# A change to a kernel

A Trainium2 kernel in raw Bass. Each change is traced through the code before it is run; then its result is given, and at the end why.

## The inputs

The reference program's inputs, by name, type and shape:

~~~text
L0_attn_x: float32 [4, 1024, 256]
L0_attn_Wq: float32 [256, 256]
L0_attn_Wk: float32 [256, 256]
L0_attn_Wv: float32 [256, 256]
L0_attn_Wf1: float32 [256, 32]
L0_attn_Wf2: float32 [32, 256]
L0_attn_Wbeta: float32 [256, 8]
L0_attn_Wog1: float32 [256, 32]
L0_attn_Wog2: float32 [32, 256]
L0_attn_norm_w: float32 [256]
L0_attn_Wo: float32 [256, 256]
L0_ffn_w1: float32 [8, 1024, 256]
L0_ffn_w2: float32 [8, 256, 512]
L0_ffn_router_w: float32 [8, 256]
~~~

## The kernel

This version passes the check below. Parts that the changes do not touch are left out, as marked.

~~~python
import numpy as np
from contextlib import ExitStack
import concourse.bass as bass
from concourse import mybir
F32 = mybir.dt.float32
I32 = mybir.dt.int32
U32 = mybir.dt.uint32
ALU = mybir.AluOpType
ACT = mybir.ActivationFunctionType
AX = mybir.AxisListType
P = 128
BATCH, SEQ, DIM = 4, 1024, 256
TOKENS = BATCH * SEQ
KCH = DIM // P
EXPERTS, INNER, TOPK = 8, 512, 2
TILES = TOKENS // P
ICH = INNER // P
LN_EPS = 1e-5
SLOTS = TOKENS * TOPK // P + EXPERTS - 1
PAIRS = SLOTS // 2
assert SLOTS == 2 * PAIRS + 1
SPARE_TILES = EXPERTS - 1
READY = 4
ROOM = TOKENS + P
XS_SPARE = EXPERTS * ROOM
XS_ROWS = XS_SPARE + SPARE_TILES * P
XW = DIM + 4
SUM_ROWS = TOKENS + (EXPERTS + SPARE_TILES) * P
GROUPS = 4
GT = TOKENS // P // GROUPS
HEADS, HD = 8, 32
HQ = P // HD
CHAINS = (HEADS // HQ) * BATCH
RANK = 32
EPS = 1e-6
CT = 16
SUB = 2 * CT
UN = 16
PT = CT * UN
PASSES = SEQ // PT
GS = CT + 1
LEVELS = (8, 4, 2, 1)
LW, RW = 16, 24
LOW, PAIR = 3, 2
FE = 12 * CT // 2
# ... lines 46 to 57 left out
        def _(sp):
            for x in runs[0::3]:
                sp.sem_clear(x)
        @block.scalar
        def _(act):
            for x in runs[1::3]:
                act.sem_clear(x)
        @block.vector
        def _(dve):
            for x in runs[2::3]:
                dve.sem_clear(x)
def ffn_constants():
# ... lines 70 to 73 left out
    e = np.arange(EXPERTS)
    row = np.concatenate([
        (e[None, :] < e[:, None]).ravel(),
        e, e * ROOM,
        np.arange(TOKENS // P) * P, np.arange(SLOTS),
# ... lines 79 to 84 stand in the diff
def refine(dve, link, root, var, tmp):
    link(dve.tensor_tensor(tmp[:, :], root[:, :], root[:, :], ALU.mult))
# ... lines 87 to 97 stand in the diff
            sb(n, [P, GT, EXPERTS]) for n in ("prob", "rank", "both", "slot", "pick"))
        self.tmax, self.tsum = sb("tmax", [P, GT]), sb("tsum", [P, GT])
        self.beats, self.ties = sb("beats", [P, GT * 64]), sb("ties", [P, GT * 64])
        self.sel, self.upto = sb("sel", [P, TOPK, GT, EXPERTS]), sb("upto", [P, EXPERTS, GT])
        self.slot_f, self.wtop = sb("slot_f", [P, TOPK, GT]), sb("wtop", [P, TOPK, GT])
        self.p_t, self.p_g, self.p_c = banks[0:2], banks[2:4], banks[4:6]
        (self.s_stat, self.s_var, self.s_ln, self.s_std, self.s_xn, self.s_tr, self.s_xt, self.s_gate, self.s_sub, self.s_exp,
         self.s_both, self.s_cnt, self.s_rows, self.s_own) = (
            sem("r_" + n) for n in "stat var ln std xn tr xt gate sub exp both cnt rows own".split())
# ... lines 107 to 114 left out
    def lasting(sb, cst):
        return {"lower": sb("lower", [P, P]), "ones": sb("ones", [P, P]), "row": sb("row", [P, cst["row"].shape[1]]),
                "part": sb("part", [P, 1 + GT]), "next": sb("next", [P, EXPERTS])}
# ... lines 118 to 192 left out
        before = r.p_c[0][:, 0:GT * EXPERTS].rearrange("p (i e) -> p i e", e=EXPERTS)
# ... lines 194 to 222 left out
    def gate_tensor(self, pe, g):
        r, b = self, g % len(self.rows)
        def gate(i):
# ... lines 226 to 243 left out
    def count_tensor(self, pe, g):
        r = self
        pe.wait_ge(r.s_both, g + 1)
        if g > 0:
            pe.wait_ge(r.s_rows, g)
# ... lines 249 to 269 stand in the diff
        cnt, ntile, tend, room = (tb(n, [P, EXPERTS]) for n in ("cnt", "ntile", "tend", "room"))
        done, tile_f = tb("done", [P, SLOTS, EXPERTS]), tb("tile_f", [P, SLOTS])
        def link(ins):
            r.link(dve, ins)
        dve.tensor_copy(t.tail[:, :], r.next[0:1, :]).then_inc(t.s_tail, 1)
# ... lines 275 to 282 left out
        link(dve.tensor_reduce(t.tab_f[:, :], done[:, :, :], AX.X, ALU.add))
        dve.tensor_scalar(t.tab_f[:, :], t.tab_f[:, :], float(EXPERTS - 1), None, ALU.min)
        link(dve.tensor_tensor(done[:, :, :], done[:, :, :], room[:, :].unsqueeze(1).to_broadcast(big), ALU.mult))
        link(dve.tensor_reduce(tile_f[:, :], done[:, :, :], AX.X, ALU.add))
        link(dve.tensor_tensor(tile_f[:, :], tile_f[:, :], r.COUNT, ALU.add))
# ... lines 288 to 301 stand in the diff
        def sb(name, shape, dt=F32, at=ctx):
            return at.enter_context(nc.sbuf_tensor(f"{tag}_{name}", shape, dt))
        def sem(name):
            sems.append(ctx.enter_context(nc.semaphore(f"{tag}_{name}")))
            return sems[-1]
        psum = [ctx.enter_context(nc.psum_tensor(f"{tag}_bank{i}", [P, 512], F32)) for i in range(8)]
        ident, rw = sb("ident", [P, P]), sb("rw", [P, KCH, EXPERTS])
        wts = Weights(sb, sem)
        table = Table(sb, sem)
        with ExitStack() as rctx:
            def rb(name, shape, dt=F32):
                return sb(name, shape, dt, rctx)
# ... lines 314 to 322 stand in the diff
                    for g in range(GROUPS):
                        for b in range(BATCH):
                            sp.dma_start(x[g][:, 2 * b:2 * b + 2, :], x_in[b * SEQ + g * PT:b * SEQ + (g + 1) * PT, :].rearrange("(i p) d -> p i d", p=P)).then_inc(s_x[g], 16)
                        if g == 0:
                            sp.dma_start(ident[:, :], a["ident"]).then_inc(s_cst, 16)
                            sp.dma_start(rw[:, :, :], a["rwt"]).then_inc(s_cst, 16)
                            Routing.load(sp, lasting, a, s_cst)
                    for g in range(GROUPS):
# ... lines 331 to 340 stand in the diff
                def _(dve):
                    dve.wait_ge(s_cst, 16 * 6)
                    r.link(dve, Routing.start(dve, lasting))
                    for g in range(GROUPS + 1):
                        if g < GROUPS:
                            dve.wait_ge(s_x[g], 16 * BATCH)
                            for i in range(GT):
                                r.stats_vector(dve, x[g], i)
                            r.moments_vector(dve, g)
                        if g > 0:
                            r.logits_vector(dve, g - 1)
                        if g < GROUPS:
                            r.norm_vector(dve, g, x[g])
                        if g > 0:
                            r.choose_vector(dve, g - 1)
                    table.vector(dve, r, rb)
                @block.scalar
                def _(act):
                    act.preload_act_table_set("natural_log_exp_and_others")
                    for g in range(GROUPS + 1):
                        if g < GROUPS:
                            r.std_scalar(act, g)
                        if g > 0:
                            r.choose_scalar(act, g - 1)
                        if g < GROUPS:
                            r.turn_scalar(act, g)
                @block.tensor
                def _(pe):
                    pe.wait_ge(s_cst, 16 * 6)
                    for g in range(GROUPS + 1):
                        if g > 0:
                            r.count_tensor(pe, g - 1)
                        if g < GROUPS:
# ... lines 374 to 386 stand in the diff
def ffn_second(nc, tag, a, table, x2, out, xs, pool_sems):
    with ExitStack() as ctx:
        sems = []
        def sb(name, shape, dt=F32, at=ctx):
            return at.enter_context(nc.sbuf_tensor(f"{tag}_{name}", shape, dt))
        def sem(name):
            sems.append(ctx.enter_context(nc.semaphore(f"{tag}_{name}")))
            return sems[-1]
        psum = [ctx.enter_context(nc.psum_tensor(f"{tag}_bank{i}", [P, 512], F32)) for i in range(8)]
        ident, s_copy = sb("ident", [P, P]), sem("copy")
        def copy_out(sp):
            for g in range(GROUPS):
                rows = slice(g * TOKENS // GROUPS, (g + 1) * TOKENS // GROUPS)
# ... lines 400 to 404 left out
class Weights:
    def __init__(self, sb, sem):
        self.w1, self.w2 = sb("w1", [P, EXPERTS * KCH * 2 * INNER]), sb("w2", [P, EXPERTS * ICH * DIM])
        self.s = sem("w")
    def load(self, sp, a, which):
        for e in which:
            if e > 0:
                sp.wait_ge(self.s, 32 * e)
            sp.dma_start(self.w1[:, e * 2048:(e + 1) * 2048].rearrange("p (k f) -> p k f", k=KCH), a["w1t"][e]).then_inc(self.s, 16)
            sp.dma_start(self.w2[:, e * 1024:(e + 1) * 1024].rearrange("p (k f) -> p k f", k=ICH), a["w2t"][e]).then_inc(self.s, 16)
def token_rows(t, first, count):
    return t[first:first + count * P, :].rearrange("(i p) d -> p i d", p=P)
# ... lines 417 to 439 stand in the diff
            def load(m, b):
                if not early(m):
                    sp.wait_ge(s_xT, m - 1)
                    sp.wait_ge(s_wt, m - 1)
                t = sp.value_load(table.tile[0:1, bass.ds(m, 1)], min_val=0, max_val=XS_SPARE // P + SPARE_TILES - 1)
                sp.dma_start(rows[b][:, :], xs[bass.ds(t * P, P), :]).then_inc(s_in[b], 16)
            sp.dma_start(ident[:, :], a["ident"]).then_inc(s_id, 16)
# ... lines 447 to 464 left out
        def _(pe):
            def turn_rows(m, j, b):
                pe.wait_ge(s_in[b], 16 * j + 16)
                if not early(m):
                    pe.wait_ge(s_xTs, m - 1)
# ... lines 470 to 498 stand in the diff
            def expert(m):
                return pe.value_load(table.expert[0:1, bass.ds(m, 1)], min_val=0, max_val=EXPERTS - 1)
            def step(j, b, last=False):
                m = 2 * j + b
# ... lines 503 to 513 stand in the diff
            turn_rows(0, 0, 0)
            step(0, 0)
            step(0, 1)
            with pe.Fori(1, PAIRS) as j:
# ... lines 518 to 542 stand in the diff
                dve.wait_ge(s_in[b], 16 * j + 16)
                if not early(m):
                    dve.wait_ge(s_ys, m - 1)
                dve.tensor_tensor(first[b][:, :], rows[b][:, DIM + 3:DIM + 4], table.tab_f[:, bass.ds(m, 1)], ALU.is_equal).then_inc(s_first, 1)
                dve.tensor_copy(place_f[b][:, :], rows[b][:, DIM:DIM + 1]).then_inc(s_place, 1)
                dve.wait_ge(s_first, m + 1)
                dve.scalar_tensor_tensor(out=weight[b][:, :], in0=first[b][:, :], scalar=rows[b][:, DIM + 1:DIM + 2], in1=rows[b][:, DIM + 2:DIM + 3],
                                         op0=ALU.mult, op1=ALU.add).then_inc(s_wt, 1)
            def weigh(m, j, b):
                dve.wait_ge(s_y, m + 1)
# ... lines 553 to 556 left out
                dve.wait_ge(s_wt, m + 1)
                dve.tensor_scalar(yout[b][:, :], p_y[b], weight[b][:, 0:1], None, ALU.mult).then_inc(s_ys, 1)
# ... lines 559 to 573 stand in the diff
            for b in range(2):
                step(2 + b, 1, b)
            with dve.Fori(2, PAIRS) as j:
# ... lines 577 to 581 left out
        def _(pool):
            def step(m, j, b):
                pool.wait_ge(s_ys, m + 1)
                if not (isinstance(m, int) and m == 0):
                    pool.wait_ge(s_out[1 - b], 16 * j if b == 0 else 16 * j + 16)
                pool.sem_inc(s_go, 1)
                pool.indirect_dma_start(total, bass.IndirectOffsetOnAxis(ap=place[b][:, 0:1], axis=0), yout[b][:, :], None,
                                        compute_op=ALU.add).then_inc(s_out[b], 16)
            for b in range(2):
                step(b, 0, b)
            with pool.Fori(1, PAIRS) as j:
                for b in range(2):
                    step(2 * j + b, j, b)
            step(SLOTS - 1, PAIRS, 0)
            for b in range(2):
                pool.wait_ge(s_out[b], 16 * (PAIRS + 1 - b))
def attn_constants():
    c = {}
    p = np.arange(P)
    c["headsum"] = (p[:, None] // HD == p[None, :] // HD).astype(np.float32)
    hc = np.zeros((P, HD), np.float32)
    hc[p, p // HD] = 1.0
    c["headcol"] = hc
    sel = np.zeros((HEADS, 2, P), np.float32)
# ... lines 606 to 611 stand in the diff
    with ExitStack() as ctx:
        def last(name, shape, dt=F32):
            return ctx.enter_context(nc.sbuf_tensor(f"at_{name}", shape, dt))
        kept = []
        psum = [ctx.enter_context(nc.psum_tensor(f"at_bank{i}", [P, 512], F32)) for i in range(2)]
        wide = ctx.enter_context(nc.psum_tensor("at_wide", [P, 1024], F32))
        psum += [wide[:, 0:512], wide[:, 512:1024]]
        psum += [ctx.enter_context(nc.psum_tensor(f"at_bank{i}", [P, 512], F32)) for i in range(4, 8)]
        wq, wk, wv, wo = (last(n, [P, KCH, DIM]) for n in ("wq", "wk", "wv", "wo"))
        nw, rw = last("nw", [P, KCH]), last("rw", [P, KCH, EXPERTS])
        wcat = last("wcat", [P, KCH, FG])
        wrank = last("wrank", [P, DIM])
        ident, headsum, headcol = last("ident", [P, P]), last("headsum", [P, P]), last("headcol", [P, HD])
        epsk, eps4 = last("epsk", [P, 1]), last("eps4", [P, 1])
        mask = last("mask", [P, UN * GS])
        lasting = Routing.lasting(last, cst)
        k, v, gt = (last(n, [P, CHAINS, PT]) for n in ("k", "v", "gt"))
        qb = last("qb", [P, 2, CHAINS, PT])
        kb, q = qb[:, 0, :, :], qb[:, 1, :, :]
# ... lines 631 to 636 stand in the diff
        for n in ("w", "init", "stat", "in0", "in1"):
            kept.append(ctx.enter_context(nc.semaphore(f"at_{n}")))
        s_w, s_init, s_stat, *s_x = kept
        begin = ctx.enter_context(ExitStack())
        first_rows = {n: begin.enter_context(nc.sbuf_tensor(f"begin_{n}", [P, BATCH * PT // P, DIM], F32)) for n in ("xa", "ya")}
        first_rows["stats"] = begin.enter_context(nc.sbuf_tensor("begin_stats", [P, BATCH * PT // P, 6], F32))
        with nc.Block() as block:
            @block.sync
            def _(sp):
                for b in range(BATCH):
                    sp.dma_start(first_rows["xa"][:, 2 * b:2 * b + 2, :], token_rows(x1, b * SEQ, PT // P)).then_inc(s_x[b // 2], 16)
                for dst, src in ((wq, "wq"), (wk, "wk"), (wv, "wv"), (wo, "wo"), (wcat, "wcat"), (rw, "rwt")):
                    sp.dma_start(dst[:, :, :], w[src]).then_inc(s_w, 16)
                sp.dma_start(wrank[0:RANK, :], w["wf2"]).then_inc(s_w, 16)
                sp.dma_start(wrank[RANK:2 * RANK, :], w["wog2"]).then_inc(s_w, 16)
                sp.dma_start(wrank[2 * RANK:FG, :], cst["negsel"]).then_inc(s_w, 16)
                sp.dma_start(nw[:, :], w["nw"]).then_inc(s_w, 16)
# ... lines 654 to 659 stand in the diff
                dve.memset(eps4[:, :], 4 * EPS)
                dve.memset(mask[:, :], 1.0).then_inc(s_init, 1)
# ... lines 662 to 667 stand in the diff
                    for i in range(h * BATCH * PT // P // 2, (h + 1) * BATCH * PT // P // 2):
                        dve.bn_stats(stats[:, i, :], xa[:, i, :]).then_inc(s_stat, 1)
                dve.wait_ge(s_w, 16 * 17)
                for c in range(KCH):
                    dve.tensor_scalar(wo[:, c, :], wo[:, c, :], nw[:, c:c + 1], None, ALU.mult)
                Routing.start(dve, lasting)
        env = locals()
        def emission(tag):
            scope, sems = ExitStack(), []
            def sb(name, shape, dt=F32, at=scope):
                return at.enter_context(nc.sbuf_tensor(f"{tag}_{name}", shape, dt))
            def sem(name):
                sems.append(scope.enter_context(nc.semaphore(f"{tag}_{name}")))
# ... lines 681 to 703 stand in the diff
                    between(nc, sb, sem, psum, s, nxt, env, b, routing)
                clear(nc, sems)
        scope, sb, sem, sems = emission("begin")
        with scope:
            between(nc, sb, sem, psum, None, 0, env, {"o": None, "xr": None, **first_rows}, routing)
# ... lines 709 to 717 left out
def between(nc, sb, sem, psum, prev, nxt, env, z, routing):
    (x2, xs, wq, wk, wo, wcat, wrank, ident, headsum, epsk, eps4, k, q, kb, gt, xT, fg, lf, table, pool_sems) = (
        env[n] for n in ("x2 xs wq wk wo wcat wrank ident headsum epsk eps4 k q kb gt xT fg lf table pool_sems").split())
    o, xr, xa, ya, stats = (z[n] for n in ("o", "xr", "xa", "ya", "stats"))
    ends, begins = prev is not None, nxt is not None
    NT = BATCH * PT // P
    JOBS = [(t, w, g, c) for t, w in ((k, wk), (q, wq)) for g, c in QUARTERS]
    SQUARES = [psum[i] for i in (3, 2, 0, 1)]
    def rows(t, n, b, first=0):
        return t[bass.ds(first + b * SEQ + n * PT, PT), :].rearrange("(i p) d -> p i d", p=P)
    with ExitStack() as scope:
        def tb(name, shape, dt=F32):
            return sb(name, shape, dt, at=scope)
# ... lines 731 to 734 left out
        s_st = sem("st")
# ... lines 736 to 738 left out
        s_y, s_sqy, s_ssy, s_ly, s_ry, s_yn, s_wo, s_out = (sem("y" + n) for n in ("y", "sq", "ss", "l", "r", "n", "wo", "out"))
        s_f, s_a, s_e, s_l, s_lf, s_zero = (sem(n) for n in ("f", "a", "e", "l", "lf", "lz"))
        s_sq, s_ss, s_n1, s_n2, s_kn, s_bb, s_kb = (sem(n) for n in ("sq", "ss", "n1", "n2", "kn", "bb", "kb"))
# ... lines 742 to 749 stand in the diff
                stores = 0
                if ends:
                    for b in range(BATCH):
                        sp.wait_ge(s_out, 2 * b + 2)
# ... lines 754 to 760 stand in the diff
            @block.gpsimd
            def _(pool):
                if ends:
                    for j, (g, c) in enumerate(QUARTERS):
                        pool.wait_ge(s_y, j + 1)
                        if j >= 2:
                            pool.wait_ge(s_ssy, j - 1)
                        pool.tensor_tensor(sqy[j % 2][:, :], both(o, g, c), both(o, g, c), ALU.mult).then_inc(s_sqy, 1)
                if begins:
                    for j, (g, c) in enumerate(QUARTERS):
                        pool.wait_ge(s_ev, j + 1)
# ... lines 772 to 783 stand in the diff
                    t, w, g, c = JOBS[j]
                    if j >= 3:
                        pe.wait_ge(s_ev, j - 2)
                    for kc in range(KCH):
# ... lines 788 to 801 left out
                if ends:
                    pe.wait_ge(s_yn, 4)
                    for i in range(NT):
                        b, half = i // 2, i % 2
# ... lines 806 to 916 left out
            def _(dve):
# ... lines 918 to 967 left out
                if begins:
                    dve.wait_ge(s_bt, 1)
                    dve.tensor_scalar(fg[2 * RANK:FG, :], fg[2 * RANK:FG, :], 1.0, None, ALU.add).then_inc(s_beta, 1)
                    for j, (g, c) in enumerate(QUARTERS):
                        dve.wait_ge(s_n2, j + 1)
                        dve.tensor_tensor(both(k, g, c), both(k, g, c), rn[j % 2][:, :], ALU.mult).then_inc(s_kn, 1)
                        dve.wait_ge(s_kn, j + 1)
                        dve.wait_ge(s_bb, j + 1)
# ... lines 976 to 982 stand in the diff
    with ExitStack() as outer:
        a_sb = sb("a_sb", [P, CHAINS * UN, PAIR * RW], at=outer)
        a_top = sb("a_top", [P, CHAINS * UN, RW], at=outer)
        s_tk, s_tst = sem("tk"), [sem(f"tst{i}") for i in range(2)]
        fsum = [sb(f"fsum{i}", [P, UN // 4 * FE], at=outer) for i in range(2)]
        tk = sb("tk", [P, HQ, FE], at=outer)
        def chain(n):
            return n // 2 + HALVES * (n % 2)
        def regroup(sp, n):
            c = chain(n)
            sp.wait_ge(s_tst[n % 2], 16 * 4 * (n // 2 + 1))
            sp.dma_start(tk[c * UN:(c + 1) * UN, :, :], f_scr[c].rearrange("h (u x) -> u h x", u=UN)).then_inc(s_tk, 16)
        with ExitStack() as scope:
            def tb(name, shape):
                return sb(name, shape, at=scope)
# ... lines 998 to 1014 left out
            s_A, s_At, s_ts, s_go = sem("A"), sem("At"), sem("ts"), sem("ago")
# ... lines 1016 to 1034 left out
            with nc.Block() as block:
# ... lines 1036 to 1221 left out
                def _(sp):
                    for n in range(CHAINS):
                        if n > 0:
                            regroup(sp, n - 1)
                        sp.wait_ge(s_tse, n + 1)
# ... lines 1227 to 1236 stand in the diff
    ng, tm = tb("ng", [P, HQ * HS]), tb("tm", [P, HQ * HS])
    aq = tb("aq", [P, CT, HQ, SUB])
    zz, pr = tb("zz", [P, HQ * CT * CT]), tb("pr", [P, 3, HQ * CT * CT])
    s_zero, s_one, s_tp, s_ev, s_fine = sem("zero"), sem("one"), sem("tp"), sem("gev"), sem("fine")
# ... lines 1241 to 1243 left out
    KEYS, GROUPS = 4 * LOW, 6 * LOW
# ... lines 1245 to 1271 left out
        return bass.AP(tensor=tk, offset=first, ap=[[HQ * FE, P]] + inner)
    def inverse(eng):
        n = [0]
        def step(ins):
            n[0] += 1
            ins.then_inc(s_inv, 1)
            if n[0] > 1:
                eng.wait_ge(s_inv, n[0] - 1)
        for size, m in enumerate(SIZES):
# ... lines 1281 to 1309 left out
            def xmult(kk):
                rows = m - kk
                out = blk(tm, m, m, 0, m) if kk == 0 else pv[kk % 3][:, :, 0:rows, :]
                return eng.tensor_tensor(out, blk(tm, m + kk, rows, m + kk, m, di=0), z[:, :, kk:kk + 1, :].to_broadcast([P, blocks, rows, m]), ALU.mult)
            def xadd(kk):
                rows = m - kk
                out = blk(tm, m + kk, rows, 0, m)
                return eng.tensor_tensor(out, out, pv[kk % 3][:, :, 0:rows, :], ALU.add)
            product(zmult, zadd)
            product(xmult, xadd)
        assert n[0] == STEPS
    with nc.Block() as block:
# ... lines 1322 to 1330 stand in the diff
                if n >= 8:
                    pe.wait_ge(s_ev, n - 7)
                for cc in range(4):
                    t = pe.transpose(psum[n % 8][:, cc * P:(cc + 1) * P], column(n, cc), ident[:, :])
                t.then_inc(s_tp, 1)
            for n in range(12):
                if n == 0:
                    pe.wait_ge(s_ev, GROUPS)
# ... lines 1339 to 1358 left out
                for cc in range(4):
                    src = aq[:, 4 * n + cc, :, :] if n < 4 else tc[:, 4 * (n - 4) + cc, :, :]
# ... lines 1361 to 1363 left out
        def _(act):
            def zeros(shape):
                return bass.AP(tensor=mask, offset=0, ap=[[UN * GS, P]] + [[0, n] for n in shape])
# ... lines 1367 to 1379 left out
            for n in range(GROUPS):
# ... lines 1381 to 1384 left out
                bank = psum[n % 8][:, :].rearrange("p (c h l i) -> p h c l i", c=4, h=HQ, l=2)
                parts = [(slice(0, P), level - 1)] if level > 0 else [(slice(0, P // 2), 0), (slice(P // 2, P), 1)]
                for cc, cnt, isq, row0, i0, l0, width in runs(n):
                    for part, l in parts:
                        src = bank[part, :, cc:cc + cnt, l, l0:l0 + width]
# ... lines 1390 to 1417 left out
        def _(dve):
            dve.memset(tm[:, :].rearrange("p (h j s) -> p h j s", h=HQ, s=SUB + 1)[:, :, :, 0:1], 1.0).then_inc(s_one, 1)
            dve.wait_ge(s_tk, 16 * CHAINS)
            dst = bass.AP(tensor=tm, offset=SUB, ap=[[HQ * HS, P], [4 * (SUB + 1), HQ * CT // 2], [2 * (SUB + 1), 2]])
            dve.tensor_copy(dst, sums(0, [[12, HQ * CT // 2], [1, 2]])).then_inc(s_diag, 1)
            dst = bass.AP(tensor=ng, offset=2 * SUB, ap=[[HQ * HS, P], [4 * (SUB + 1), HQ * CT // 2], [SUB, 2], [1, 2]])
            dve.tensor_copy(dst, sums(6, [[12, HQ * CT // 2], [2, 2], [1, 2]])).then_inc(s_fine, 1)
            dve.wait_ge(s_one, 1)
            dve.wait_ge(s_diag, 1)
            inverse(dve)
def scan(nc, sb, sem, psum, s, env, z, nxt):
    k, q, kb, v, eg, ek, ta, S = (env[n] for n in "k q kb v eg ek ta S".split())
    o, xa, stats, s_pre, s_nxt = (z[n] for n in ("o", "xa", "stats", "pre", "nxt"))
    NT = BATCH * PT // P
# ... lines 1432 to 1434 left out
    with ExitStack() as scope:
        def tb(name, shape):
            return sb(name, shape, at=scope)
# ... lines 1438 to 1443 left out
        R, U, D, dS = ([tb(f"{n}{i}", [P, HC, HD]) for i in range(2)] for n in ("R", "U", "D", "dS"))
        b_p = [psum[f][:, 0:HC * RO].rearrange("p (c x) -> p c x", c=HC) for f in range(2)]
        b_u = [psum[2 + f][:, 0:HC * HD] for f in range(2)]
        s_pad, s_go = sem("pad"), sem("go")
        s_kq, s_kd, s_kr, s_ta, s_vi = sem("kq"), sem("kd"), sem("kr"), sem("ta"), sem("vi")
# ... lines 1449 to 1458 stand in the diff
                sp.wait_ge(s_pre, 16 * BATCH)
            @block.gpsimd
            def _(pool):
# ... lines 1462 to 1521 left out
            def _(act):
                for f in range(2):
                    act.sem_inc(s_O[f], 1)
                def stage(u, b, first):
                    if not first:
                        act.wait_ge(s_d[1], u - 1)
                    row = ta[:, bass.ds(u, 1), :, :].rearrange("p a c j -> p (a c) j")
                    act.copy(tu[b][:, :, :], row[:, :, 0:SUB])
                    act.copy(ar[b][:, :, 0:CT], row[:, :, SUB:KQ]).then_inc(s_ta, 1)
                def step(u, b, first, last):
                    for f in range(2):
                        act.wait_ge(s_u[f], u + 1)
                        if not (isinstance(u, int) and u == 0):
                            act.wait_ge(s_d[f], u)
                        act.copy(U[f][:, :, :].rearrange("p c v -> p (c v)"), b_u[f]).then_inc(s_U[f], 1)
                    for f in range(2):
                        act.wait_ge(s_dS[f], u + 1)
                        act.copy(o[:, HC * f:HC * f + HC, bass.ds(u * CT, CT)], b_p[f][:, :, SUB:KQ]).then_inc(s_O[f], 1)
                    if not last:
                        stage(u + 2, b, False)
# ... lines 1542 to 1551 left out
            def _(dve):
# ... lines 1553 to 1555 left out
                def step(u, b, last, row=None):
# ... lines 1557 to 1572 left out
                    for f in range(2):
# ... lines 1574 to 1578 left out
                        dve.tensor_tensor(S[:, ch, :], D[f][:, :, :], dS[f][:, :, :], ALU.add).then_inc(s_S[f], 1)
# ... lines 1580 to 1585 left out
                with dve.Fori(1, STAT // 2) as j:
                    for b in range(2):
                        step(2 * j + b, b, False)
                if nxt is not None:
                    dve.wait_ge(s_nxt, 16 * BATCH)
# ... lines 1591 to 1599 stand in the diff
                    dve.wait_ge(s_stat, NT)
def pool_dma_semaphores(nc, ctx, tag):
    return {n: ctx.enter_context(nc.semaphore(f"{tag}_{n}")) for n in ("scat", "out0", "out1")}
def macaron(nc, a, x, out):
    def scratch(name, shape):
        return nc.dram_tensor(name, shape, F32, kind="Internal").ap()
# ... lines 1606 to 1612 stand in the diff
        table = Table(sb, lambda n: ctx.enter_context(nc.semaphore(f"table_{n}")))
        attn(nc, x1, x2, xs, a, scratch("f", [CHAINS, HQ, UN * FE]), table, pool_sems[1])
        ffn_second(nc, "ffn2", a, table, x2, out, xs, pool_sems[1])
# ... lines 1616 to 1642 left out
~~~

## The check

Each version is built for the chip and then run in the instruction-level simulator with its race detector on. The run must end, and the outputs must be finite and agree with the reference within bounds. A version can fail by a data race, a semaphore race, a deadlock, NaN or inf, wrong values, a read of memory that it has not written, or a refusal by the build. The simulator fills memory that was never written with NaN and refuses most reads of bytes that still belong to an earlier tile.

## Change 1, to the kernel above

~~~diff
--- before.py
+++ after.py
@@ -79,6 +79,10 @@
     ]).astype(np.float32)
     c["row"] = np.repeat(row[None, :], P, 0)
     p = np.arange(P, dtype=np.float32)[:, None]
+    empty = np.zeros((EXPERTS + SPARE_TILES, P, XW), np.float32)
+    empty[:, :, DIM] = TOKENS + np.arange((EXPERTS + SPARE_TILES) * P).reshape(-1, P)
+    empty[:, :, XW - 1] = -1.0
+    c["empty"] = empty
     i = np.arange(GT, dtype=np.float32)[None, :]
     c["part"] = np.concatenate([p, p + SEQ * (i // (GT // BATCH)) + P * (i % (GT // BATCH))], 1).astype(np.float32)
     return c
@@ -87,11 +91,10 @@
     link(dve.scalar_tensor_tensor(out=tmp[:, :], in0=tmp[:, :], scalar=-0.5, in1=var[:, :], op0=ALU.mult, op1=ALU.mult))
     link(dve.scalar_tensor_tensor(out=root[:, :], in0=tmp[:, :], scalar=1.5, in1=root[:, :], op0=ALU.add, op1=ALU.mult))
 class Routing:
-    def __init__(self, lasting, sb, sem, banks, rw, ident, buffers):
+    def __init__(self, lasting, sb, sem, banks, rw, ident, rows, slot_u):
         self.rw, self.ident = rw, ident
         self.lower, self.ones, self.row, self.part, self.next = (lasting[n] for n in ("lower", "ones", "row", "part", "next"))
-        self.rows = [sb(f"rows{i}", [P, GT, XW]) for i in range(buffers)]
-        self.slot_u = [sb(f"slot_u{i}", [P, TOPK, GT], U32) for i in range(buffers)]
+        self.rows, self.slot_u = rows, slot_u
         self.stats, self.xt = sb("stats", [P, GT, 6]), [sb(f"xt{i}", [P, KCH, P]) for i in range(2)]
         self.mean, self.var, self.rstd, self.dm = (sb(n, [P, GT]) for n in ("mean", "var", "rstd", "dm"))
         self.prob, self.rank, self.both, self.slot, self.pick = (
@@ -249,21 +252,16 @@
         flat = r.both[:, :, :].rearrange("p i e -> p (i e)")
         pe.matmul(r.p_c[0][:, 0:GT * EXPERTS], r.lower[:, :], flat, start=True, stop=True).then_inc(r.s_cnt, 1)
         pe.matmul(r.p_c[1][:, 0:GT * EXPERTS], r.ones[:, :], flat, start=True, stop=True).then_inc(r.s_cnt, 1)
-    def scatter(self, pool, b, i, c, xs, s_scat):
-        pool.indirect_dma_start(xs, bass.IndirectOffsetOnAxis(ap=self.slot_u[b][:, c, i:i + 1], axis=0),
-                                self.rows[b][:, i, :], None).then_inc(s_scat, 16)
+def scatter(pool, rows, slot_u, xs, s_scat):
+    for i in range(GT):
+        for c in range(TOPK):
+            pool.indirect_dma_start(xs, bass.IndirectOffsetOnAxis(ap=slot_u[:, c, i:i + 1], axis=0), rows[:, i, :], None).then_inc(s_scat, 16)
 class Table:
     def __init__(self, sb, sem):
         self.tab_f = sb("tab_f", [P, SLOTS])
         self.expert, self.tile = sb("tab_e", [1, SLOTS], I32), sb("tab_t", [1, SLOTS], I32)
         self.tail = sb("tail", [1, EXPERTS], I32)
-        self.s_tab, self.s_tail, self.s_zero = sem("t_tab"), sem("t_tail"), sem("t_zero")
-    def empty(self, pool, rows, part):
-        pool.memset(rows[:, :, :], 0.0).then_inc(self.s_zero, 1)
-        pool.wait_ge(self.s_zero, 1)
-        for i in range(EXPERTS + SPARE_TILES):
-            pool.tensor_scalar(rows[:, i, DIM:DIM + 1], part, float(TOKENS + i * P), None, ALU.add)
-        pool.memset(rows[:, :, XW - 1:XW], -1.0).then_inc(self.s_zero, 1)
+        self.s_tab, self.s_tail = sem("t_tab"), sem("t_tail")
     def vector(self, dve, r, tb):
         t = self
         need = tb("need", [P, EXPERTS, TOKENS // P])
@@ -288,14 +286,13 @@
         dve.tensor_copy(t.expert[:, :], t.tab_f[0:1, :]).then_inc(t.s_tab, 1)
         dve.tensor_copy(t.tile[:, :], tile_f[0:1, :]).then_inc(t.s_tab, 1)
     def tails(self, sp, empty, xs, s):
-        sp.wait_ge(self.s_zero, 2)
         sp.wait_ge(self.s_tail, 1)
         for e in range(EXPERTS):
             row = sp.value_load(self.tail[0:1, e:e + 1], min_val=0, max_val=XS_SPARE - P)
-            sp.dma_start(xs[bass.ds(row, P), :], empty[:, e, :]).then_inc(s, 16)
+            sp.dma_start(xs[bass.ds(row, P), :], empty[e]).then_inc(s, 16)
 def spare_rows(eng, empty, xs, s):
     for m in range(SPARE_TILES):
-        eng.dma_start(xs[XS_SPARE + m * P:XS_SPARE + (m + 1) * P, :], empty[:, EXPERTS + m, :]).then_inc(s, 16)
+        eng.dma_start(xs[XS_SPARE + m * P:XS_SPARE + (m + 1) * P, :], empty[EXPERTS + m]).then_inc(s, 16)
 def ffn_first(nc, tag, x_in, x1, a, xs, pool_sems):
     with ExitStack() as ctx:
         sems = []
@@ -314,9 +311,9 @@
             s_cst, s_init, s_copy = sem("cst"), sem("init"), sem("copy")
             s_x = [sem(f"x{g}") for g in range(GROUPS)]
             x = [rb(f"x{i}", [P, GT, DIM]) for i in range(GROUPS)]
-            empty = rb("empty", [P, EXPERTS + SPARE_TILES, XW])
             lasting = Routing.lasting(rb, a)
-            r = Routing(lasting, rb, sem, psum, rw, ident, GROUPS)
+            r = Routing(lasting, rb, sem, psum, rw, ident, [rb(f"rows{i}", [P, GT, XW]) for i in range(GROUPS)],
+                        [rb(f"slot_u{i}", [P, TOPK, GT], U32) for i in range(GROUPS)])
             with nc.Block() as block:
                 @block.sync
                 def _(sp):
@@ -331,10 +328,9 @@
                         sp.wait_ge(s_x[g], 16 * BATCH)
                         for b in range(BATCH):
                             sp.dma_start(token_rows(x1, b * SEQ + g * PT, PT // P), x[g][:, 2 * b:2 * b + 2, :]).then_inc(s_copy, 16)
-                    sp.wait_ge(table.s_zero, 2)
-                    spare_rows(sp, empty, xs, s_init)
+                    spare_rows(sp, a["empty"], xs, s_init)
                     wts.load(sp, a, range(READY))
-                    table.tails(sp, empty, xs, s_init)
+                    table.tails(sp, a["empty"], xs, s_init)
                     sp.wait_ge(s_init, 16 * (SPARE_TILES + EXPERTS))
                     sp.wait_ge(s_copy, 16 * BATCH * GROUPS)
                 @block.vector
@@ -374,13 +370,9 @@
                             r.gate_tensor(pe, g)
                 @block.gpsimd
                 def _(pool):
-                    pool.wait_ge(s_cst, 16 * 6)
-                    table.empty(pool, empty, r.part[:, 0:1])
                     for g in range(GROUPS):
                         pool.wait_ge(r.s_rows, g + 1)
-                        for i in range(GT):
-                            for c in range(TOPK):
-                                r.scatter(pool, g, i, c, xs, pool_sems["scat"])
+                        scatter(pool, r.rows[g], r.slot_u[g], xs, pool_sems["scat"])
                     pool.wait_ge(pool_sems["scat"], 16 * TOPK * GT * GROUPS)
         experts(nc, ctx, sb, sem, psum, a, ident, table, wts, READY, xs, x1, pool_sems)
         clear(nc, sems)
@@ -417,23 +409,28 @@
 def experts(nc, ctx, sb, sem, psum, a, ident, table, wts, loaded, xs, total, pool_sems, finish=None):
     rows = [sb(f"tile{i}", [P, XW]) for i in range(2)]
     rowsT = [sb(f"tileT{i}", [P, KCH * P]) for i in range(2)]
-    gate = [sb(f"gate{i}", [P, INNER]) for i in range(2)]
-    actT = [sb(f"actT{i}", [P, ICH * P]) for i in range(2)]
+    inner = [sb(f"inner{i}", [P, ICH * P]) for i in range(2)]
     yout = [sb(f"yout{i}", [P, DIM]) for i in range(2)]
     place = [sb(f"place{i}", [P, 1], U32) for i in range(2)]
     first, weight, place_f = ([sb(f"{n}{i}", [P, 1]) for i in range(2)] for n in ("first", "weight", "place_f"))
     s_out = [pool_sems["out0"], pool_sems["out1"]]
     w1, w2 = wts.w1, wts.w2
+    half_now = [[sb(f"{n}{i}", [P, KCH, INNER]) for i in range(2)] for n in ("gate_now", "up_now")]
     p_x = [psum[0][:, 0:DIM], psum[1][:, 0:DIM]]
     p_g, p_u = [psum[2], psum[3]], [psum[4], psum[5]]
-    p_t = p_g
     p_y = [psum[6][:, 0:DIM], psum[7][:, 0:DIM]]
     s_in = [sem(f"in{i}") for i in range(2)]
     s_xT, s_xTs, s_first, s_place, s_wt = sem("xT"), sem("xTs"), sem("first"), sem("place"), sem("wt")
     s_g, s_u, s_silu, s_act = sem("g"), sem("u"), sem("silu"), sem("act")
-    s_aT, s_aTs, s_y, s_ys, s_go, s_id = sem("aT"), sem("aTs"), sem("y"), sem("ys"), sem("go"), sem("id")
+    s_now = [sem("gate_now"), sem("up_now")]
+    s_y, s_ys, s_go, s_id = sem("y"), sem("ys"), sem("go"), sem("id")
     def early(m):
         return isinstance(m, int) and m < 2
+    def fetch(eng, copy, m, b, half):
+        e = eng.value_load(table.expert[0:1, bass.ds(m, 1)], min_val=0, max_val=EXPERTS - 1)
+        eng.wait_ge(wts.s, e * 32 + 32)
+        src = w1[:, :].rearrange("p (e k s f) -> p e k s f", e=EXPERTS, k=KCH, s=2)[:, bass.ds(e, 1), :, half, :]
+        copy(half_now[half][b][:, :, :], src.rearrange("p e k f -> p (e k) f")).then_inc(s_now[half], 1)
     with nc.Block() as block:
         @block.sync
         def _(sp):
@@ -470,29 +467,25 @@
                 for k in range(KCH):
                     t = pe.transpose(p_x[b][:, k * P:(k + 1) * P], rows[b][:, k * P:(k + 1) * P], ident[:, :])
                 t.then_inc(s_xT, 1)
-            def up(m, b, e, half):
+            def up(m, b, half):
+                pe.wait_ge(s_now[half], m + 1)
                 if half == 0:
-                    pe.wait_ge(wts.s, e * 32 + 32)
                     pe.wait_ge(s_xTs, m + 1)
                     if not early(m):
-                        pe.wait_ge(s_aTs, m - 1)
+                        pe.wait_ge(s_act, m - 1)
                 bank = (p_g if half == 0 else p_u)[b]
-                for k in range(KCH):
-                    t = pe.matmul(bank[:, :], rowsT[b][:, k * P:(k + 1) * P],
-                                  w1[:, bass.ds(e * 2048 + (k * 1024 + half * INNER), INNER)],
-                                  start=(k == 0), stop=(k == KCH - 1))
+                for i in range(ICH):
+                    for k in range(KCH):
+                        t = pe.matmul(bank[:, i * P:(i + 1) * P],
+                                      half_now[half][b][:, k, i * P:(i + 1) * P],
+                                      rowsT[b][:, k * P:(k + 1) * P], start=(k == 0), stop=(k == KCH - 1))
                 t.then_inc(s_g if half == 0 else s_u, 1)
-            def turn_act(m, b):
+            def down(m, b, e):
                 pe.wait_ge(s_act, m + 1)
-                for k in range(ICH):
-                    t = pe.transpose(p_t[b][:, k * P:(k + 1) * P], gate[b][:, k * P:(k + 1) * P], ident[:, :])
-                t.then_inc(s_aT, 1)
-            def down(m, b, e):
-                pe.wait_ge(s_aTs, m + 1)
                 if not early(m):
                     pe.wait_ge(s_ys, m - 1)
                 for k in range(ICH):
-                    t = pe.matmul(p_y[b], actT[b][:, k * P:(k + 1) * P],
+                    t = pe.matmul(p_y[b], inner[b][:, k * P:(k + 1) * P],
                                   w2[:, bass.ds(e * 1024 + k * DIM, DIM)],
                                   start=(k == 0), stop=(k == ICH - 1))
                 t.then_inc(s_y, 1)
@@ -503,11 +496,8 @@
                 lead = isinstance(m, int) and m == 0
                 if not last:
                     turn_rows(m + 1, j + (b == 1), 1 - b)
-                e = expert(m)
-                up(m, b, e, 0)
-                if not lead:
-                    turn_act(m - 1, 1 - b)
-                up(m, b, e, 1)
+                up(m, b, 0)
+                up(m, b, 1)
                 if not lead:
                     down(m - 1, 1 - b, expert(m - 1))
             pe.wait_ge(s_id, 16)
@@ -518,25 +508,27 @@
                 step(j, 0)
                 step(j, 1)
             step(PAIRS, 0, last=True)
-            turn_act(SLOTS - 1, 0)
             down(SLOTS - 1, 0, expert(SLOTS - 1))
         @block.scalar
         def _(act):
-            def step(m, b):
+            def step(m, b, last=False):
                 act.wait_ge(s_xT, m + 1)
                 if not early(m):
                     act.wait_ge(s_u, m - 1)
                 act.copy(rowsT[b][:, :], p_x[b]).then_inc(s_xTs, 1)
                 act.wait_ge(s_g, m + 1)
                 if not early(m):
-                    act.wait_ge(s_aT, m - 1)
-                act.activation(gate[b][:, :], p_g[b][:, :], ACT.Silu).then_inc(s_silu, 1)
+                    act.wait_ge(s_y, m - 1)
+                act.activation(inner[b][:, :], p_g[b][:, :], ACT.Silu).then_inc(s_silu, 1)
+                if not last:
+                    fetch(act, act.copy, m + 1, 1 - b, 0)
+            fetch(act, act.copy, 0, 0, 0)
             for b in range(2):
                 step(b, b)
             with act.Fori(1, PAIRS) as j:
                 for b in range(2):
                     step(2 * j + b, b)
-            step(SLOTS - 1, 0)
+            step(SLOTS - 1, 0, last=True)
         @block.vector
         def _(dve):
             def meta(m, j, b):
@@ -559,15 +551,14 @@
             def step(m, j, b, last=False):
                 dve.wait_ge(s_silu, m + 1)
                 dve.wait_ge(s_u, m + 1)
-                dve.tensor_tensor(gate[b][:, :], gate[b][:, :], p_u[b][:, :], ALU.mult).then_inc(s_act, 1)
+                dve.tensor_tensor(inner[b][:, :], inner[b][:, :], p_u[b][:, :], ALU.mult).then_inc(s_act, 1)
+                if not last:
+                    fetch(dve, dve.tensor_copy, m + 1, 1 - b, 1)
                 if not (isinstance(m, int) and m == 0):
                     weigh(m - 1, j if b == 1 else j - 1, 1 - b)
                 if not last:
                     meta(m + 1, j + (b == 1), 1 - b)
-                dve.wait_ge(s_aT, m + 1)
-                if not early(m):
-                    dve.wait_ge(s_y, m - 1)
-                dve.tensor_copy(actT[b][:, :], p_t[b][:, :]).then_inc(s_aTs, 1)
+            fetch(dve, dve.tensor_copy, 0, 0, 1)
             meta(0, 0, 0)
             for b in range(2):
                 step(b, 0, b)
@@ -606,6 +597,8 @@
     for g in range(2):
         sel[g * HQ + p // HD, g, p] = -1.0
     c["negsel"] = sel.reshape(HEADS, 2 * P)
+    n = np.arange(TOPK * GT).reshape(1, TOPK, GT)
+    c["unused"] = (XS_ROWS + n * P + p[:, None, None]).astype(np.uint32)
     return c
 def attn(nc, x1, x2, xs, w, f_scr, table, pool_sems):
     cst = w
@@ -631,6 +624,7 @@
         eg, ek = last("eg", [P, CHAINS, UN * GS]), last("ek", [P, CHAINS, UN * GS])
         lf = ek
         fg = last("fg", [FG, BATCH * PT])
+        kept_rows, kept_slots = last("kept_rows", [P, GT, XW]), last("kept_slots", [P, TOPK, GT], U32)
         xT = gt[:, :, :].rearrange("p (k c) t -> p k (c t)", k=KCH)
         S = last("S", [P, CHAINS, HD])
         ta = last("ta", [P, UN, CHAINS, SUB + CT])
@@ -654,6 +648,8 @@
                 for dst, src in ((ident, "ident"), (headsum, "headsum"), (headcol, "headcol")):
                     sp.dma_start(dst[:, :], cst[src]).then_inc(s_w, 16)
                 Routing.load(sp, lasting, cst, s_w)
+                sp.dma_start(kept_slots[:, :, :], cst["unused"]).then_inc(s_w, 16)
+                sp.wait_ge(s_w, 16 * 18)
             @block.vector
             def _(dve):
                 dve.memset(epsk[:, :], EPS)
@@ -662,6 +658,7 @@
                 dve.wait_ge(s_init, 1)
                 dve.memset(mask[:, :].rearrange("p (u s) -> p u s", s=GS)[:, :, 0:1], 0.0)
                 dve.memset(S[:, :, :], 0.0)
+                dve.memset(kept_rows[:, :, :], 0.0)
                 xa, stats = first_rows["xa"], first_rows["stats"]
                 for h in range(2):
                     dve.wait_ge(s_x[h], 16 * BATCH // 2)
@@ -681,23 +678,21 @@
                 return sems[-1]
             return scope, sb, sem, sems
         def routing(sb, sem, banks):
-            return Routing(lasting, sb, sem, banks, rw, ident, 1)
-        def fetched(sb, sem, begins):
+            return Routing(lasting, sb, sem, banks, rw, ident, [kept_rows], [kept_slots])
+        def fetched(sem):
             b = dict.fromkeys(("o", "xr", "xa", "ya", "stats"))
-            if begins:
-                b["xa"] = sb("xa", [P, BATCH * PT // P, DIM])
             b.update({n: sem(n) for n in ("pre", "nxt")})
             return b
         def rows(sb, z, b, begins):
             b["o"], b["xr"] = sb("o", [P, CHAINS, PT], at=z), sb("xr", [P, BATCH * PT // P, DIM], at=z)
             if begins:
-                b["ya"] = sb("ya", [P, BATCH * PT // P, DIM], at=z)
+                b["xa"], b["ya"] = (sb(n, [P, BATCH * PT // P, DIM], at=z) for n in ("xa", "ya"))
                 b["stats"] = sb("stats", [P, BATCH * PT // P, 6], at=z)
         def one(tag, s, nxt):
             scope, sb, sem, sems = emission(tag)
             with scope:
-                b = fetched(sb, sem, nxt is not None)
-                decays_and_triangles(nc, sb, sem, psum, s, env, b, nxt)
+                b = fetched(sem)
+                decays_and_triangles(nc, sb, sem, psum, s, env)
                 with ExitStack() as z:
                     rows(sb, z, b, nxt is not None)
                     scan(nc, sb, sem, psum, s, env, b, nxt)
@@ -742,8 +737,6 @@
         r = None
         if ends:
             r = routing(lambda n, sh, dt=F32: sb("r_" + n, sh, dt, at=scope), sem, [psum[0], psum[1]] + [psum[3][:, i * P:(i + 1) * P] for i in range(4)])
-            if not begins:
-                empty = tb("empty", [P, EXPERTS + SPARE_TILES, XW])
         with nc.Block() as block:
             @block.sync
             def _(sp):
@@ -754,7 +747,7 @@
                         sp.dma_start(rows(x2, prev, b), xr[:, 2 * b:2 * b + 2, :]).then_inc(s_st, 16)
                         stores += 16
                 if not begins:
-                    table.tails(sp, empty, xs, s_st)
+                    table.tails(sp, env["cst"]["empty"], xs, s_st)
                     stores += 16 * EXPERTS
                 if stores:
                     sp.wait_ge(s_st, stores)
@@ -772,12 +765,9 @@
                         pool.tensor_tensor(sqk[j][:, :], both(k, g, c), both(k, g, c), ALU.mult).then_inc(s_sq, 1)
                 if ends:
                     if not begins:
-                        table.empty(pool, empty, r.part[:, 0:1])
-                    pool.wait_ge(r.s_rows, 1)
-                    for i in range(GT):
-                        for c in range(TOPK):
-                            r.scatter(pool, 0, i, c, xs, pool_sems["scat"])
-                    pool.wait_ge(pool_sems["scat"], (prev + 1) * (16 * TOPK * GT))
+                        pool.wait_ge(r.s_rows, 1)
+                        scatter(pool, r.rows[0], r.slot_u[0], xs, pool_sems["scat"])
+                        pool.wait_ge(pool_sems["scat"], (PASSES + 1) * (16 * TOPK * GT))
             @block.tensor
             def _(pe):
                 def job(j):
@@ -976,7 +966,7 @@
                         dve.tensor_tensor(both(kb, g, c), both(k, g, c), psum[4 + j][:, :], ALU.mult).then_inc(s_kb, 1)
                 if ends and not begins:
                     table.vector(dve, r, tb)
-def decays_and_triangles(nc, sb, sem, psum, s, env, z, nxt):
+def decays_and_triangles(nc, sb, sem, psum, s, env):
     (k, q, kb, qb, lf, eg, ek, mask, headcol, f_scr) = (
         env[n] for n in "k q kb qb lf eg ek mask headcol f_scr".split())
     HALVES = CHAINS // 2
@@ -1227,10 +1217,10 @@
                         for x in range(4):
                             sp.dma_start(f_scr[chain(n), :, x * UN // 4 * FE:(x + 1) * UN // 4 * FE],
                                          fsum[n % 2][x * HD:x * HD + HQ, :]).then_inc(s_tst[n % 2], 16)
-        invert(nc, outer, sb, sem, psum, s, env, a_sb, a_top, tk, s_tk, regroup, z, nxt)
+        invert(nc, outer, sb, sem, psum, s, env, a_sb, a_top, tk, s_tk, regroup)
 def pass_rows(t, n, b, first=0):
     return t[bass.ds(first + b * SEQ + n * PT, PT), :].rearrange("(i p) d -> p i d", p=P)
-def invert(nc, scope, sb, sem, psum, s, env, a_sb, a_top, tk, s_tk, regroup, z, nxt):
+def invert(nc, scope, sb, sem, psum, s, env, a_sb, a_top, tk, s_tk, regroup):
     ident, ta, mask, xT, fg, wv, wrank, v, gt = (env[n] for n in "ident ta mask xT fg wv wrank v gt".split())
     def tb(name, shape):
         return sb(name, shape, at=scope)
@@ -1322,9 +1312,10 @@
         @block.sync
         def _(sp):
             regroup(sp, CHAINS - 1)
-            if nxt is not None:
-                for b in range(BATCH):
-                    sp.dma_start(z["xa"][:, 2 * b:2 * b + 2, :], pass_rows(env["x1"], nxt, b)).then_inc(z["nxt"], 16)
+        @block.gpsimd
+        def _(pool):
+            scatter(pool, env["kept_rows"], env["kept_slots"], env["xs"], env["pool_sems"]["scat"])
+            pool.wait_ge(env["pool_sems"]["scat"], (s + 1) * (16 * TOPK * GT))
         @block.tensor
         def _(pe):
             for n in range(GROUPS):
@@ -1449,10 +1440,13 @@
         s_r, s_u, s_d, s_Rt, s_R, s_dec, s_dS, s_S, s_U, s_O = ([sem(f"{n}{f}") for f in range(2)] for n in
             ("r", "u", "d", "Rts", "Rs", "dec", "dSs", "Ss", "Us", "Os"))
         s_stat = sem("nstat")
-        STAT = 4
+        STAT = 6
         with nc.Block() as block:
             @block.sync
             def _(sp):
+                if nxt is not None:
+                    for b in range(BATCH):
+                        sp.dma_start(xa[:, 2 * b:2 * b + 2, :], pass_rows(env["x1"], nxt, b)).then_inc(s_nxt, 16)
                 for b in range(BATCH):
                     sp.wait_ge(s_S[1], 2 * b + 5)
                     sp.dma_start(z["xr"][:, 2 * b:2 * b + 2, :], pass_rows(env["x1"], s, b)).then_inc(s_pre, 16)
@@ -1591,9 +1585,6 @@
                 with dve.Fori(STAT // 2, (STAT + NT) // 2) as j:
                     for b in range(2):
                         step(2 * j + b, b, False, 2 * j + b - STAT if nxt is not None else None)
-                with dve.Fori((STAT + NT) // 2, UN // 2 - 1) as j:
-                    for b in range(2):
-                        step(2 * j + b, b, False)
                 step(UN - 2, 0, False)
                 step(UN - 1, 1, True)
                 if nxt is not None:
@@ -1606,7 +1597,7 @@
     with ExitStack() as ctx:
         pool_sems = [pool_dma_semaphores(nc, ctx, tag) for tag in ("pool1", "pool2")]
         x1, x2 = scratch("x1", [SUM_ROWS, DIM]), scratch("x2", [SUM_ROWS, DIM])
-        xs = scratch("xs", [XS_ROWS, XW])
+        xs = scratch("xs", [XS_ROWS + TOPK * GT * P, XW])
         ffn_first(nc, "ffn1", x, x1, a, xs, pool_sems[0])
         def sb(name, shape, dt=F32):
             return ctx.enter_context(nc.sbuf_tensor(f"table_{name}", shape, dt))
~~~

### Trace

1. The diff, hunk by hunk.
- `ffn_constants`: adds DRAM constant `empty`, 15 x 128 x 260.
- `Routing.__init__`: takes `rows` and `slot_u` from the caller.
- `scatter`: becomes a function with the 8 x 2 loop inside.
- `Table`: loses `empty` and `s_zero`; `tails` and `spare_rows` read DRAM `empty[e]`.
- `ffn_first`: drops the SBUF `empty`, the sync wait on `s_zero`, and the pool wait on `s_cst`.
- `experts`: `inner` replaces `gate`/`actT`; `half_now` (four buffers), `s_now` and `fetch` are new; `turn_act`, `s_aT`, `s_aTs` go; operands of `up` swap.
- `attn_constants`: adds `unused`, [128, 2, 8].
- `attn`: `kept_rows`, `kept_slots`; one more DMA on `s_w` and a sync wait of 16 * 18; a memset of `kept_rows`.
- `routing`/`fetched`/`rows`/`one`: `xa` moves into scope `z`.
- `between`: the scatter runs only at the last pass, count `PASSES + 1`.
- `invert`: its `xa` load is replaced by a pool scatter.
- `scan`: loads `xa`, `STAT` 4 to 6, the trailing loop removed.
- `macaron`: `xs` gains 2 * 8 * 128 = 2048 rows.

2. `empty`: does the DRAM form supply the same bytes? Entry e, row p, column `DIM` holds 4096 + e*128 + p. The old `tensor_scalar` added `TOKENS + i * P` to `part`, whose first column is p. Column 259 is -1 and the rest zero, as before. The shape [128, 260] of `empty[e]` matches `xs[bass.ds(row, P), :]`. The removed `s_zero` waits guarded only the pool's fill, which has gone. `tails` keeps `sp.wait_ge(self.s_tail, 1)`. The contents agree.

3. `ffn_first` pool: does dropping `pool.wait_ge(s_cst, 16 * 6)` uncover a read? The pool now reads only `r.rows[g]` and `r.slot_u[g]`, after `pool.wait_ge(r.s_rows, g + 1)`. That line covers it.

4. `experts`, `fetch`. For m = 0, ACT and DVE read `table.expert`, wait `wts.s >= e * 32 + 32`, and copy a [128, 2, 512] half into `half_now[half][0]`, giving `s_now[half]` = 1. Index strides: e steps 2048, k steps 1024, s steps 512; merging a size-1 e with k is regular. Gate is s = 0 and up is s = 1, matching the old `k * 1024 + half * INNER`. PE waits `s_now[half] >= m + 1`, so `w2` of that expert has also landed, since `wts.s` counts both loads.
Overwrite at m = 2: ACT fetches into `half_now[0][0]` in step(1), after `s_g >= 2`. Matmuls complete in program order, so the gate matmuls of m = 0 have finished. DVE likewise follows `s_u >= 2`. The last step fetches nothing, so m runs from 0 to `SLOTS - 1` once each.

5. `up` arithmetic and banks. `half_now[...][:, k, i*128:...]` is stationary, K = 128 input rows and M = 128 inner columns; `rowsT` is moving, N = 128 tokens. The output is inner x tokens, so `inner[b][:, k*P:(k+1)*P]` is the transposed operand that `down` wants. Four groups share a bank, each k = 0 with start; could a later start spoil an earlier group? The Trainium skill's PSUM page says `first_mm` clears bits and not data; each group is finished before the next begins, so its sums stand.
Reuse of banks at m = 2: `pe.wait_ge(s_act, m - 1)` = 1, so DVE's read of `p_u[0]` is done, and DVE had waited on `s_silu`, so ACT's read of `p_g[0]` is done too. `inner[0]` is rewritten at m = 2 after `s_y >= 1`, that is down(0). No cycle: PE in step(1) needs `s_now` = 2, given after gate and up of m = 0, both issued in step(0); down(0) follows up(1).

6. Delayed scatter. `PASSES` = 4. Invert of s = 0 scatters the zeros to rows `XS_ROWS + n*128 + p`, n up to 15, inside the enlarged `xs`; count 256 = (0 + 1) * 16 * 16. s = 3 gives 1024, and the final `between` gives 1280 = (4 + 1) * 256. Each invert waits for completion before its block ends, ahead of the next `between` that rewrites `kept_rows`. `kept_rows` is memset in the first block by DVE, and `kept_slots` is loaded there with sync waiting for 16 * 18. Both are ready before invert.

7. `scan`. `xa` is loaded at the start on `s_nxt`, and DVE keeps `dve.wait_ge(s_nxt, 16 * BATCH)`. With `STAT` = 6, NT = 8: `Fori(1, 3)` covers 2..5, `Fori(3, 7)` covers 6..13 with rows 0..7, then 14 and 15. All sixteen steps occur.

8. Count on `s_w` in the first block of `attn`. DMAs: six weights (`wq` to `rw`), three pieces of `wrank`, `nw`, three of ident/headsum/headcol, then `Routing.load`. In `ffn_first`, six in all with ident and rw make `Routing.load` four. So 6 + 3 + 1 + 3 + 4 = 17. The change adds `sp.dma_start(kept_slots[:, :, :], cst["unused"]).then_inc(s_w, 16)`, the 18th, total 288.
The DVE wait is unchanged: `dve.wait_ge(s_w, 16 * 17)`, that is 272, followed by reads of `wo`, `nw` and by `Routing.start(dve, lasting)`. Is the eighteenth DMA held back until 272 is reached? Sync issues it right after `Routing.load(sp, lasting, cst, s_w)`, and the printed sync wait comes after it. So nothing orders it with the DVE wait.

9. Following that through: all 18 are in flight. If `kept_slots` posts its 16 before, say, `nw` or the `row` constant has posted its own, 272 is met with one of the needed loads missing; mixed partial increments meet it too. The DMA page of the Trainium skill states that completion is not FIFO per issuing engine and that two in-flight DMAs sharing a semaphore can satisfy an earlier count. Before the change 272 was the full total, so no other increment could stand in. Now a different set of increments can meet the wait. Elsewhere `Weights.load` waits `32 * e` before issuing more on its semaphore; here no such line exists.

10. Space: `half_now` adds 16 KiB and `inner` saves 4 KiB per partition in `experts`; `kept_rows` is 8320 bytes, while Routing's local copy goes. The total cannot be formed from the printed lines.

11. Weighing: the FFN rewrite, the delayed scatter and the scan shift all close. The wait of 272 out of 288 remains open on every schedule as a wait that different increments can meet, early in attention. Stale `wo`/`nw` reads would be its consequence, a data race second to the semaphore one. The forecast is a semaphore race at `dve.wait_ge(s_w, 16 * 17)`.

Verdict before the run: it fails with a semaphore race (chance of passing: 6 in 100).

### Result

The version failed with a semaphore race.

~~~text
SemaphoreRace: DVE (I-2387) waits for semaphore $149 at_w >= 272, which can be met by SP (I-2348) (incremented it to 16), SP (I-2349) (incremented it to 32), SP (I-2350) (incremented it to 48), SP (I-2351) (incremented it to 64), SP (I-2352) (incremented it to 80), SP (I-2353) (incremented it to 96), SP (I-2354) (incremented it to 112), SP (I-2355) (incremented it to 128), SP (I-2356) (incremented it to 144), SP (I-2357) (incremented it to 160), SP (I-2358) (incremented it to 176), SP (I-2359) (incremented it to 192), SP (I-2360) (incremented it to 208), SP (I-2361) (incremented it to 224), SP (I-2362) (incremented it to 240), SP (I-2363) (incremented it to 256), SP (I-2364) (incremented it to 272) and also by SP (I-2349) (incremented it to 32), SP (I-2350) (incremented it to 48), SP (I-2351) (incremented it to 64), SP (I-2352) (incremented it to 80), SP (I-2353) (incremented it to 96), 
~~~

## Trying a fix

Steps 8 and 9 found this: DVE's `at_w >= 272` is `dve.wait_ge(s_w, 16 * 17)`, now one DMA short of 288. The printed alternative starts at I-2349, omitting I-2348; the message is then cut. Raising the wait to the new total leaves no substitute increment.

~~~diff
--- before.py
+++ after.py
@@ -665,5 +665,5 @@
                     for i in range(h * BATCH * PT // P // 2, (h + 1) * BATCH * PT // P // 2):
                         dve.bn_stats(stats[:, i, :], xa[:, i, :]).then_inc(s_stat, 1)
-                dve.wait_ge(s_w, 16 * 17)
+                dve.wait_ge(s_w, 16 * 18)
                 for c in range(KCH):
                     dve.tensor_scalar(wo[:, c, :], wo[:, c, :], nw[:, c:c + 1], None, ALU.mult)
~~~

Eighteen DMAs give 288 and both printed waits on `s_w` now ask for 288, so every increment is needed and none can stand in for another. DVE waits on a load that sync issues unconditionally, so no cycle arises. The remaining risk is a fault that the first one hid, in the expert rewrite, the delayed scatter or the scan; the trace's counts there agree. The build reached the run, which speaks against a shortage of space. Chance of passing: 86 in 100.

The patched version passed the check.

The run confirms that with the wait at the full total the race is gone and no other fault shows in the simulator; the patched version was not run on a chip. The patch cures the fault and keeps the whole change. DVE's scaling of `wo` now also waits for `kept_slots`, which it does not read. A sync wait for 272 before that load would be another place, untried.

## Why change 1 failed

A wait for at least a count is safe from an increment that it did not count where that increment is ordered after the wait, or after the increments that it counted. The extra load was ordered after neither. The message shows two sets of increments that can each meet the wait, and the DMA page of the Trainium skill gives the same hazard for two DMAs in flight on one semaphore. Before the change the wait asked for the full total. A chip could scale `wo` before `wo` or `nw` has landed.

The trace in hindsight. The forecast was right, and steps 8 and 9 decided it; their counts recount correctly. Step 7 took scan steps 0 and 1 from left-out lines, and step 8 inferred the four loads of `Routing.load` from the wait of `16 * 6` in `ffn_first`. The space doubt in step 10 is settled by the build having gone through. The patched version passes with the rewritten FFN, the delayed scatter and the moved `xa` unchanged, so the simulator raises no objection to them.

To carry over. When a change adds a DMA to a semaphore that several loads share, recount every wait on that semaphore, on all engines: a wait for the old total is no longer a wait for all of the old loads unless the new load is issued only after that total was reached.
